# Transposing both feed-forward weight matrices with DMA transposes from the ScalarE queue instead of TensorE transposes through PSUM

A Trainium2 kernel in raw Bass, reviewed for correctness before it was run.

## The reference

~~~python
import numpy as np
import jax
import jax.numpy as jnp
def _softmax(x, axis=-1):
    return jax.nn.softmax(x, axis=axis)
def _gelu(x):
    return jax.nn.gelu(x, approximate=True)
def _silu(x):
    return jax.nn.silu(x)
def _sigmoid(x):
    return jax.nn.sigmoid(x)
def _layernorm(x, axis=-1, eps=1e-05):
    m = jnp.mean(x, axis=axis, keepdims=True)
    v = jnp.var(x, axis=axis, keepdims=True)
    return (x - m) / jnp.sqrt(v + eps)
def _scatter_add(tgt, idx, src, axis=0):
    return tgt.at[idx].add(src)
def _segment_sum(src, seg, n):
    return jax.ops.segment_sum(src, seg, n)
kernel_name = 'mk_adaln_ffn_d2_seqx_r4_490808'
def setup_inputs(seed: int=0):
    np.random.seed(seed)
    _w = jnp.asarray
    def _rec_inputs():
        import jax
        import jax.numpy as jnp
        _rk = jax.random.key(seed)
        x = -0.000125 + 0.9999 * jax.random.normal(jax.random.fold_in(_rk, 1), (64, 64, 1024), jnp.float32)
        _lenS = 64 - jax.random.randint(jax.random.fold_in(_rk, 7), (64,), 0, max(1, 64 // 4) + 1, jnp.int32)
        _lenS2 = 64 - jax.random.randint(jax.random.fold_in(_rk, 8), (64,), 0, max(1, 64 // 4) + 1, jnp.int32)
        cond_128 = 0.0061147 + 1.02565 * jax.random.normal(jax.random.fold_in(_rk, 11), (64, 128), jnp.float32)
        fside_S_0 = -0.022604 + 0.987366 * jax.random.normal(jax.random.fold_in(_rk, 12), (64,), jnp.float32)
        return (x, cond_128, fside_S_0)
    x, cond_128, fside_S_0 = _rec_inputs()
    def _L0_cond_setup():
        import jax, jax.numpy as jnp
        import numpy as np
        K = 8
        T = 1.0
        D_EMBD = 128
        IN_C = 64
        OUT_C = 64
        BS = 32
        H = 1024
        HID = 128
        key = jax.random.key(seed)
        ks = jax.random.split(key, 10)
        s = lambda fan_in: 1.0 / np.sqrt(fan_in)
        return {'x': jax.random.normal(ks[0], (BS, IN_C, H), dtype=jnp.float32), 'embedding': jax.random.normal(ks[1], (BS, D_EMBD), dtype=jnp.float32), 'W0': jax.random.normal(ks[2], (D_EMBD, HID), dtype=jnp.float32) * s(D_EMBD), 'b0': jnp.zeros((HID,), dtype=jnp.float32), 'W1': jax.random.normal(ks[3], (HID, HID), dtype=jnp.float32) * s(HID), 'b1': jnp.zeros((HID,), dtype=jnp.float32), 'W2': jax.random.normal(ks[4], (HID, K), dtype=jnp.float32) * s(HID), 'b2': jnp.zeros((K,), dtype=jnp.float32), 'weight': jax.random.normal(ks[5], (K, OUT_C, IN_C, 1), dtype=jnp.float32) * s(IN_C), 'bias_k': jax.random.normal(ks[6], (K, OUT_C), dtype=jnp.float32) * 0.1}
    _L0_cond_all = _L0_cond_setup()
    _L0_cond_in = {k: v for k, v in _L0_cond_all.items() if k in ('W0', 'b0', 'W1', 'b1', 'W2', 'b2', 'weight', 'bias_k')}
    del _L0_cond_all
    def _L0_ffn_setup():
        import jax, jax.numpy as jnp
        import numpy as np
        FP8_MAX = 448.0
        def quantize_tensorwise(x):
            amax = jnp.max(jnp.abs(x))
            inv_scale = jnp.maximum(amax, jnp.asarray(1e-12, x.dtype)) / FP8_MAX
            q = (x / inv_scale).astype(jnp.float8_e4m3fn)
            return (q, inv_scale)
        key = jax.random.key(seed)
        k1, k2, k3 = jax.random.split(key, 3)
        x = jax.random.normal(k1, (4, 256, 1024), dtype=jnp.float32)
        weight = jax.random.normal(k2, (1024, 1024), dtype=jnp.float32) * 0.02
        bias = jax.random.normal(k3, (1024,), dtype=jnp.float32)
        return {'x': x, 'weight': weight, 'bias': bias}
    _L0_ffn_all = _L0_ffn_setup()
    _L0_ffn_in = {k: v for k, v in _L0_ffn_all.items() if k in ('weight', 'bias')}
    del _L0_ffn_all
    def _L1_cond_setup():
        import jax, jax.numpy as jnp
        import numpy as np
        from jax import lax
        N, C_IN, L = (32, 64, 1024)
        C_OUT, K, GROUPS = (64, 9, 4)
        C_DIM, PAD, STRIDE = (128, 4, 1)
        key = jax.random.key(seed)
        k1, k2, k3, k4, k5 = jax.random.split(key, 5)
        x = jax.random.normal(k1, (N, C_IN, L), dtype=jnp.float32)
        c = jax.random.normal(k2, (N, C_DIM), dtype=jnp.float32)
        weight = jax.random.normal(k3, (C_OUT, C_IN // GROUPS, K), dtype=jnp.float32)
        c_weight = jax.random.normal(k4, (C_OUT, C_DIM), dtype=jnp.float32)
        bias = jax.random.normal(k5, (C_OUT,), dtype=jnp.float32)
        return {'x': x, 'c': c, 'weight': weight, 'c_weight': c_weight, 'bias': bias}
    _L1_cond_all = _L1_cond_setup()
    _L1_cond_in = {k: v for k, v in _L1_cond_all.items() if k in ('weight', 'c_weight')}
    del _L1_cond_all
    def _L1_ffn_setup():
        import jax, jax.numpy as jnp
        import numpy as np
        NBITS = 4
        GROUP_SIZE = 128
        def _dequant(W_q, scale, zero):
            N, K = W_q.shape
            G = K // GROUP_SIZE
            Wg = W_q.reshape(N, G, GROUP_SIZE).astype(jnp.float16)
            Wd = (Wg - zero[:, :, None]) * scale[:, :, None]
            return Wd.reshape(N, K)
        key = jax.random.key(seed)
        k1, k2, k3, k4, k5 = jax.random.split(key, 5)
        B, S, K, N = (2, 512, 1024, 1024)
        G = K // GROUP_SIZE
        x = jax.random.normal(k1, (B, S, K), dtype=jnp.float16)
        W_q = jax.random.randint(k2, (N, K), 0, 2 ** NBITS, dtype=jnp.int32)
        scale = (jax.random.uniform(k3, (N, G), dtype=jnp.float32) * 0.01 + 0.001).astype(jnp.float16)
        zero = (jax.random.uniform(k4, (N, G), dtype=jnp.float32) * 2 ** NBITS).astype(jnp.float16)
        bias = jax.random.normal(k5, (N,), dtype=jnp.float16)
        return {'x': x, 'W_q': W_q, 'scale': scale, 'zero': zero, 'bias': bias}
    _L1_ffn_all = _L1_ffn_setup()
    _L1_ffn_in = {k: v for k, v in _L1_ffn_all.items() if k in ('W_q', 'scale', 'zero', 'bias')}
    del _L1_ffn_all
    return {'x': x, 'cond_128': cond_128, 'fside_S_0': fside_S_0, 'L0_cond_W0': _L0_cond_in['W0'], 'L0_cond_b0': _L0_cond_in['b0'], 'L0_cond_W1': _L0_cond_in['W1'], 'L0_cond_b1': _L0_cond_in['b1'], 'L0_cond_W2': _L0_cond_in['W2'], 'L0_cond_b2': _L0_cond_in['b2'], 'L0_cond_weight': _L0_cond_in['weight'], 'L0_cond_bias_k': _L0_cond_in['bias_k'], 'L0_ffn_weight': _L0_ffn_in['weight'], 'L0_ffn_bias': _L0_ffn_in['bias'], 'L1_cond_weight': _L1_cond_in['weight'], 'L1_cond_c_weight': _L1_cond_in['c_weight'], 'L1_ffn_W_q': _L1_ffn_in['W_q'], 'L1_ffn_scale': _L1_ffn_in['scale'], 'L1_ffn_zero': _L1_ffn_in['zero'], 'L1_ffn_bias': _L1_ffn_in['bias']}
def reference(x, cond_128, fside_S_0, L0_cond_W0, L0_cond_b0, L0_cond_W1, L0_cond_b1, L0_cond_W2, L0_cond_b2, L0_cond_weight, L0_cond_bias_k, L0_ffn_weight, L0_ffn_bias, L1_cond_weight, L1_cond_c_weight, L1_ffn_W_q, L1_ffn_scale, L1_ffn_zero, L1_ffn_bias):
    import jax
    import jax.numpy as jnp
    def _L0_cond_ref(x, embedding, W0, b0, W1, b1, W2, b2, weight, bias_k):
        import jax, jax.numpy as jnp
        import numpy as np
        K = 8
        T = 1.0
        D_EMBD = 128
        IN_C = 64
        OUT_C = 64
        BS = 32
        H = 1024
        HID = 128
        h = jax.nn.gelu(embedding @ W0 + b0, approximate=False)
        h = jax.nn.gelu(h @ W1 + b1, approximate=False)
        att = jax.nn.softmax((h @ W2 + b2) / T, axis=-1)
        agg_w = jnp.einsum('bk,koi->boi', att, weight[..., 0])
        agg_b = att @ bias_k
        out = jnp.einsum('boi,bih->boh', agg_w, x) + agg_b[:, :, None]
        return out
    def _L0_ffn_ref(x, weight, bias):
        import jax, jax.numpy as jnp
        import numpy as np
        FP8_MAX = 448.0
        def quantize_tensorwise(x):
            amax = jnp.max(jnp.abs(x))
            inv_scale = jnp.maximum(amax, jnp.asarray(1e-12, x.dtype)) / FP8_MAX
            q = (x / inv_scale).astype(jnp.float8_e4m3fn)
            return (q, inv_scale)
        out_shape = (*x.shape[:-1], weight.shape[0])
        xm = x.reshape(-1, x.shape[-1])
        fp8_x, x_inv_scale = quantize_tensorwise(xm)
        fp8_wt, w_inv_scale = quantize_tensorwise(weight.T)
        acc = jnp.matmul(fp8_x.astype(jnp.float32), fp8_wt.astype(jnp.float32))
        out = acc * (x_inv_scale * w_inv_scale) + bias.astype(jnp.float32)
        return out.reshape(out_shape).astype(x.dtype)
    def _L1_cond_ref(x, c, weight, c_weight, bias):
        import jax, jax.numpy as jnp
        import numpy as np
        from jax import lax
        N, C_IN, L = (32, 64, 1024)
        C_OUT, K, GROUPS = (64, 9, 4)
        C_DIM, PAD, STRIDE = (128, 4, 1)
        out = lax.conv_general_dilated(x, weight, window_strides=(STRIDE,), padding=[(PAD, PAD)], dimension_numbers=('NCH', 'OIH', 'NCH'), feature_group_count=GROUPS)
        ctx = jnp.einsum('nd,od->no', c, c_weight)
        out = out + ctx[:, :, None] + bias[None, :, None]
        return out
    def _L1_ffn_ref(x, W_q, scale, zero, bias):
        import jax, jax.numpy as jnp
        import numpy as np
        NBITS = 4
        GROUP_SIZE = 128
        def _dequant(W_q, scale, zero):
            N, K = W_q.shape
            G = K // GROUP_SIZE
            Wg = W_q.reshape(N, G, GROUP_SIZE).astype(jnp.float16)
            Wd = (Wg - zero[:, :, None]) * scale[:, :, None]
            return Wd.reshape(N, K)
        W = _dequant(W_q, scale, zero)
        out = jnp.einsum('bsk,nk->bsn', x, W)
        return out + bias
    x = x + _L0_ffn_ref(_L0_cond_ref(x, cond_128, L0_cond_W0, L0_cond_b0, L0_cond_W1, L0_cond_b1, L0_cond_W2, L0_cond_b2, L0_cond_weight, L0_cond_bias_k), L0_ffn_weight, L0_ffn_bias)
    x = x + _L1_ffn_ref(_L1_cond_ref(x, cond_128, L1_cond_weight, L1_cond_c_weight, fside_S_0), L1_ffn_W_q, L1_ffn_scale, L1_ffn_zero, L1_ffn_bias)
    return x
_drawn_inputs = setup_inputs
def setup_inputs(seed=0):
    import zlib
    import numpy as np
    out = dict(_drawn_inputs(seed))
    spreads = {'L0_cond_b0': (0.0, 0.8), 'L0_cond_b1': (0.0, 2.0), 'L0_cond_b2': (0.0, 2.0)}
    factors = {'L0_cond_W0': 5.959,
     'L0_cond_W1': 5.412,
     'L0_cond_W2': 5.12,
     'L0_cond_bias_k': 8.0,
     'L1_ffn_bias': 7.382}
    for name, (base, spread) in spreads.items():
        noise = np.random.default_rng([zlib.crc32(name.encode()), seed]).standard_normal(out[name].shape)
        drawn = base * np.exp(spread * noise) if base else spread * noise
        out[name] = jnp.asarray(drawn.astype(out[name].dtype))
    for name, factor in factors.items():
        out[name] = (out[name] * factor).astype(out[name].dtype)
    return out
~~~

## The kernel before

This version passed the check below.

Parts that the change does not touch are left out, as marked.

~~~python
import concourse.bass as bass
from concourse import mybir
from contextlib import ExitStack
def adaln_ffn_kernel(nc, x, cond, fside, cw0, cb0, cw1, cb1, cw2, cb2, cwk, cbk,
                     f0w, f0b, convw, ctxw, f1q, f1s, f1z, f1b, out):
    fp32, bf16, fp16, i32 = mybir.dt.float32, mybir.dt.bfloat16, mybir.dt.float16, mybir.dt.int32
    ALU, ACT, AX = mybir.AluOpType, mybir.ActivationFunctionType, mybir.AxisListType
    B, C, L = x.shape
    P = 128
    T = B * C // P
    NB = P // C
    K = cwk.shape[0]
    D = cond.shape[1]
    CG, TAPS = convw.shape[1], convw.shape[2]
    G = C // CG
    R8 = P // CG
    S = L // R8
    PAD = TAPS // 2
    KT = L // P
    NG = f1s.shape[1]
    H = 512
    BG = NB * G
    SW = S + 2
    FP8_MAX, FP8_STEP = 448.0, 2.0 ** 20
    FP8_LEAST = 1.5 * 2.0 ** -6 * FP8_STEP
    assert (T, KT, R8, S, BG, D, L) == (32, 8, 8, 128, 8, P, 2 * H)
    x_t = x.rearrange("(t b) c l -> t (b c) l", b=NB)
    out_t = out.rearrange("(t b) c l -> t (b c) l", b=NB)
    ctx = ExitStack()
    with ctx:
        def sb(name, shape, dt):
            return ctx.enter_context(nc.sbuf_tensor(name, shape, dt))
        def sem(name):
            return ctx.enter_context(nc.semaphore(name))
        row_bias_d = nc.dram_tensor("row_bias", (3, T, P), bf16, kind="Internal").ap()
        wkp_d = nc.dram_tensor("mixing_kernel_parts", (3, 3, K, C * C), bf16, kind="Internal").ap()
        split_d = nc.dram_tensor("split_rows", (2, P, R8 * SW * 2), fp16, kind="Internal").ap()
        Y = sb("Y", [P, (T + 2) * L], fp32)
        f0T = sb("f0T", [P, KT, L], bf16)
        f1T = sb("f1T", [P, KT, L], fp16)
        work = sb("work", [P, 7200], fp32)
        fixed = sb("fixed", [P, L], fp32)
        bias1 = sb("bias1", [P, L], fp16)
        taps16 = sb("taps16", [P, 2, 2, G, R8, CG], fp16)
        consts = sb("consts", [P, 96], fp32)
        ident = sb("ident", [P, P], fp32)
        stat = sb("stat", [P, 48], fp32)
        def slot(n, k=1):
            return Y[:, n * L:(n + k) * L]
        def slot_dyn(t):
            return Y[:, bass.ds(t * L, L)]
        def mix_src(q, par, b):
            return ps[q][par * C:(par + 1) * C, :].rearrange("p (j t b) -> p b t j", t=T, b=NB)[:, b]
        def mix_dst(q, par, b):
            o = b * C + 16 * q + par
            return mixw[b * C:(b + 1) * C, :, o:o + 15:2]
        def held(eng, value):
            return value if isinstance(value, int) else eng.snap(value)
        def w0c_dyn(r, k):
            return f1T[:, r, k * P:(k + 1) * P].bitcast(bf16)
        def w1c_dyn(n, k):
            base = Y[:, W1C_SLOT * L:(W1C_SLOT + 4) * L].bitcast(fp16)
            return base[:, bass.ds(n * L + R8 - 1 - k, S, R8)]
        def mixw_dyn(t):
            return work[:, bass.ds(t * P, P)]
        mixw = work[:, 0:T * P].rearrange("p (t m) -> p t m", t=T)
        xring = [slot(0), slot(1), work[:, T * P:T * P + L], work[:, T * P + L:T * P + 2 * L]]
        KP = 9 * K
        wkp9 = Y[0:KP, 3 * L:5 * L].bitcast(bf16)
        KC = P // K
        KF = C * C // KC
        wkf, wkr = slot(5)[:, 0:KF], slot(5)[:, KF:2 * KF]
        wkp = Y[:, 5 * L + 2 * KF:6 * L].bitcast(bf16)[:, 0:3 * KF].rearrange("p (e f) -> p e f", e=3)
        attp = Y[0:B, 6 * L:6 * L + 64].bitcast(bf16)[:, 0:KP].rearrange("p (j i k) -> p j i k", j=3, i=3)
        attr = Y[0:B, 6 * L + 64:6 * L + 64 + K]
        attpT = Y[0:KP, 6 * L + 128:6 * L + 160].bitcast(bf16)
        tapsf = slot(13).rearrange("p (o w) -> p o w", w=2 * R8)
        mlp = slot(9)
        W0_SLOT, W1_SLOT, W1C_SLOT = 20, 28, 30
        w0f = slot(W0_SLOT, 8).rearrange("p (r l) -> p r l", r=R8)
        w1i = slot(W1_SLOT, 2).bitcast(i32).rearrange("p (n l) -> p n l", n=2)
        w1c = slot(W1C_SLOT, 4).bitcast(fp16).rearrange("p (n l) -> p n l", n=KT)
        w0c = f1T[:, :, :].bitcast(bf16)
        wz = [fixed[:, :], slot(33)]
        mw0, mw1 = mlp[:, 0:128], mlp[:, 128:256]
# ... lines 86 to 100 left out
        zs = bias1[:, 7 * P:8 * P]
        zero16, scale16 = zs[:, 0:KT * NG].rearrange("p (n g) -> p n g", g=NG), \
            zs[:, KT * NG:2 * KT * NG].rearrange("p (n g) -> p n g", g=NG)
        expo = work[:, 0:L]
        qT = [work[:, L + n * H:L + (n + 1) * H].bitcast(bf16).rearrange("p (k m) -> p k m", k=KT) for n in range(2)]
        o = 2 * L
        split = work[:, o:o + R8 * SW].bitcast(fp16).rearrange("p (r s e) -> p r s e", r=R8, e=2)
        o += R8 * SW
        convin = work[:, o:o + BG * SW].bitcast(fp16).rearrange("p (g s e) -> p g s e", g=BG, e=2)
        o += BG * SW
        wsum = work[:, o:o + L]
        o += L
        y1s = [work[:, o + n * L:o + (n + 1) * L].bitcast(fp16).rearrange("p (e k m) -> p e k m", e=2, k=KT)
               for n in range(2)]
        shifted = work[0:TAPS, o:o + L]
        assert o + 2 * L <= 7200
        ctxcol = consts[:, 0:T]
        window = consts[:, 32:32 + 2 * R8]
        windowp = consts[:, 48:64].bitcast(fp16).rearrange("p (e u) -> p e u", e=2)
        tapsum = consts[:, 64:64 + TAPS]
        tapsumT = work[0:TAPS, 6250:6250 + P]
        ones_h = work[:, 6180:6244].bitcast(fp16)
        amax_t = stat[:, 0:T + 1]
        part_max, w_part = stat[:, 40:41], stat[:, 33:34]
# ... lines 125 to 133 left out
        ones = work[0:1, 6400:6400 + P]
        ident_b = bias1[:, 0:P].bitcast(bf16)
        ident_h = bias1[:, P:2 * P]
        ones_b = bias1[0:3, 2 * P:3 * P].bitcast(bf16)
        rowb3 = bias1[0:3, 3 * P:7 * P].bitcast(bf16).rearrange("p (n m) -> p n m", n=4)
        ps = [ctx.enter_context(nc.psum_tensor(f"ps{n}", [P, H], fp32)) for n in range(8)]
# ... lines 140 to 147 left out
        mlp_ev = sem("mlp_ev")
        wk_parts = sem("wk_parts")
        wk_out = sem("wk_out")
        att_parts = sem("att_parts")
        attp_mm = sem("attp_mm")
        attp_ev = sem("attp_ev")
        mix_mm = sem("mix_mm")
        mix_even = sem("mix_even")
        mix_odd = sem("mix_odd")
        bias_parts = sem("bias_parts")
        w1_cast = sem("w1_cast")
        w1_step = sem("w1_step")
        rows_out = sem("rows_out")
        taps_split = sem("taps_split")
        w_red = sem("w_red")
        w_chain = sem("w_chain")
        w_pe = sem("w_pe")
        w_step = sem("w_step")
        w0v = sem("w0v")
        w0q = [sem("w0q_even"), sem("w0q_odd")]
        w1d = sem("w1d")
        wT_mm = sem("wT_mm")
        wT_ev = sem("wT_ev")
        mixed = sem("mixed")
        mixed_ev = sem("mixed_ev")
        mixed_red = sem("mixed_red")
        x_pe = sem("x_pe")
        x_step = sem("x_step")
        ctx_done = sem("ctx_done")
        tapsum_red = sem("tapsum_red")
        tapsum_made = sem("tapsum_made")
        tapsum_mm = sem("tapsum_mm")
        window_parts = sem("window_parts")
        wsum_mm = sem("wsum_mm")
        wsum_ev = sem("wsum_ev")
        shifted_mm = sem("shifted_mm")
        shifted_ev = sem("shifted_ev")
        fixed_mm = sem("fixed_mm")
        fixed_step = sem("fixed_step")
        ld_x2 = [sem(f"ld_x2_{n}") for n in range(2)]
        pads = sem("pads")
        wide_done = sem("wide_done")
        v_done = sem("v_done")
        q_step = sem("q_step")
# ... lines 192 to 207 left out
        def _(sp):
            col = lambda a: a.rearrange("(p a) -> p a", a=1)
            row = lambda a: a.rearrange("(a n) -> a n", a=1)
            sp.dma_start(wkf, cwk.rearrange("k (c o) i a -> (k c) (o i a)", c=KC)).then_inc(ld["wk"], 16)
            for dst, src in ((emb, cond), (mw0, cw0), (mb0, col(cb0)), (mw1, cw1), (mb1, col(cb1)), (mw2, cw2),
                             (rowb, row(cb2)), (mbk, cbk), (ctw[0:C, :], ctxw), (ctw[C:P, :], ctxw)):
                sp.dma_start(dst, src).then_inc(ld["mlp"], 16)
            f0_rows = f0w.rearrange("(r s) l -> s r l", r=R8)
            def load_f0(h):
# ... lines 217 to 235 left out
            def next_tile(t, n):
                settled()
                sp.wait_ge(mixed, 2 * t + 2)
                sp.dma_start(rowb3[:, n, :], row_bias_d[:, bass.ds(t + 4, 1), :]).then_inc(ld_rb[n], 16)
                sp.dma_start(xring[n], x_t[t + 4]).then_inc(ld_x[n], 16)
            def load_f1(row, n):
                sp.dma_start(w1i[:, n, :], f1q[bass.ds(row, P), :]).then_inc(ld_f1[n], 16)
            for t in range(12):
                next_tile(t, t % 4)
# ... lines 245 to 249 left out
                if t in (6, 8):
                    load_f1((t // 2 - 3) * P, t // 2 - 3)
            with sp.Fori(0, (KT - 2) // 2, 1) as i:
                for n in range(4):
                    next_tile(4 * i + 12 + n, n)
                    if n % 2 == 0:
                        settled()
                        sp.wait_ge(w1_cast, 2 * i + 1 + n // 2)
                        load_f1(2 * P * i + (2 + n // 2) * P, n // 2)
            for t in range(24, T - 4):
# ... lines 260 to 266 left out
            def turn(t, n, conv_read):
                both, back = held(sp, 2 * t + 2), held(sp, 16 * t + 16)
                if conv_read is not None:
                    conv_read = held(sp, conv_read)
                sp.wait_ge(lo_done, both)
                sp.dma_start(split_d[n], split.rearrange("p r s e -> p (r s e)")).then_inc(split_out, 16)
                sp.wait_ge(split_out, back)
                if conv_read is not None:
                    sp.wait_ge(conv_done, conv_read)
                sp.dma_start(convin.rearrange("p g s e -> p g (s e)"),
                             split_d[n].rearrange("(g c) (r f) -> (c r) g f", g=BG, r=R8)).then_inc(split_in, 16)
            sp.wait_ge(w0q[0], R8 // 2)
            sp.dma_start(fixed[:, :], row(f0b).to_broadcast([P, L])).then_inc(ld["b0"], 16)
            sp.wait_ge(mixed, 2 * T)
            for t in range(2):
                load_x(t, t)
            sp.wait_ge(w1d, KT)
            sp.dma_start(bias1[:, :], row(f1b).to_broadcast([P, L])).then_inc(ld["b1"], 16)
            def next_x(t, n):
                settled()
                sp.wait_ge(q_done, t + 1)
                load_x(t + 2, n)
            for t in range(3):
                turn(t, t % 2, 2 * t if t else None)
                next_x(t, t % 2)
            def phase2(t, n, more):
# ... lines 293 to 310 left out
        def _(pool):
            nc.gpsimd.memset(ident[:, :], 0.0).then_inc(zeroed, 1)
            nc.gpsimd.memset(ones, 1.0).then_inc(zeroed, 1)
            pool.wait_ge(zeroed, 2)
            nc.gpsimd.affine_select(out=ident[:, :], in_=ident[:, :], compare_op=ALU.not_equal, fill=1.0, base=0,
                                    pattern=[[-1, P]], channel_multiplier=1).then_inc(ident_made, 1)
            nc.gpsimd.memset(tapsf, 0.0).then_inc(zeroed, 1)
            nc.gpsimd.memset(ones_b, 1.0).then_inc(zeroed, 1)
            pool.wait_ge(zeroed, 3)
            for r in range(R8):
                q = (r + PAD) % R8
                pool.dma_start(tapsf[r::R8, :, R8 - 1 - q:R8 - 1 - q + TAPS],
                               convw.rearrange("o c k -> c o k")).then_inc(ld["taps"], 16)
            nc.gpsimd.memset(mixw, 0.0).then_inc(zeroed, 1)
            nc.gpsimd.memset(window, 0.0).then_inc(zeroed, 1)
            nc.gpsimd.memset(ones_h, 1.0).then_inc(zeroed, 1)
            win_src = f0b.rearrange("(s r) -> s r", r=R8)
            pool.wait_ge(zeroed, 6)
            pool.dma_start(window[:, PAD:PAD + R8], win_src).then_inc(ld["window"], 16)
            pool.dma_start(window[1:P, 0:PAD], win_src[0:P - 1, R8 - PAD:R8]).then_inc(ld["window"], 16)
            pool.dma_start(window[0:P - 1, PAD + R8:], win_src[1:P, 0:PAD]).then_inc(ld["window"], 16)
            grp = lambda a: a.rearrange("p (g k) -> p g k", g=NG)
            wide = lambda a: a.unsqueeze(2).to_broadcast([P, NG, L // NG])
            pool.wait_ge(ld["zs"], 32)
            for n in range(KT):
                if n < R8 // 2:
                    r = 2 * n
                    pool.wait_ge(w_chain, 3 * r + 3)
                    nc.gpsimd.tensor_tensor(w0c[:, r, :], w0f[:, r, :], wz[0], ALU.subtract).then_inc(w0q[0], 1)
                pool.wait_ge(w1_cast, n + 1)
                nc.gpsimd.tensor_tensor(grp(w1c[:, n, :]), grp(w1c[:, n, :]), wide(zero16[:, n, :]),
                                        ALU.subtract).then_inc(w1_step, 1)
                pool.wait_ge(w1_step, n + 1)
                nc.gpsimd.tensor_tensor(grp(w1c[:, n, :]), grp(w1c[:, n, :]), wide(scale16[:, n, :]),
                                        ALU.mult).then_inc(w1d, 1)
            pool.wait_ge(x_step, 4)
            nc.gpsimd.memset(split, 0.0).then_inc(pads, 1)
        @block.scalar
        def _(act):
            for b in range(NB):
                act.dma_start(convraw[b * C:(b + 1) * C], convw).then_inc(ld["convw"], 16)
                act.dma_start(fcol[b * C:(b + 1) * C, :], fside.rearrange("(p a) -> p a", a=1)).then_inc(ld["convw"], 16)
            act.wait_ge(ident_made, 1)
            nc.scalar.copy(ident_b, ident[:, :]).then_inc(ident_cast, 1)
            nc.scalar.copy(ident_h, ident[:, :]).then_inc(ident_cast, 1)
            nc.scalar.activation(gelu_probe, ident[:, 0:1], ACT.Gelu).then_inc(ident_cast, 1)
            act.wait_ge(mlp_mm, 1)
            nc.scalar.copy(embT, ps[0][:, 0:B]).then_inc(mlp_ev, 1)
            act.wait_ge(mlp_mm, 2)
            nc.scalar.copy(ctwT, ps[7][:, 0:P]).then_inc(mlp_ev, 1)
            act.wait_ge(ld["mlp"], 160)
            act.wait_ge(mlp_mm, 3)
# ... lines 363 to 367 left out
            act.wait_ge(mlp_mm, 6)
            nc.scalar.copy(attT, ps[4][0:K, 0:B]).then_inc(mlp_ev, 1)
            act.wait_ge(attp_mm, 1)
            nc.scalar.copy(attpT, ps[1][:, :].bitcast(bf16)[0:KP, 0:B]).then_inc(attp_ev, 1)
            act.wait_ge(mlp_mm, 7)
            nc.scalar.copy(mixb, ps[5][0:B, 0:C]).then_inc(mlp_ev, 1)
            act.wait_ge(mlp_mm, 8)
            act.wait_ge(ld["convw"], 64)
            for b in range(NB):
                r = slice(b * C, (b + 1) * C)
                nc.scalar.activation(ctxcol[r, :], ps[6][r, 0:B].rearrange("p (t b) -> p b t", b=NB)[:, b],
                                     ACT.Identity, bias=fcol[r, :]).then_inc(ctx_done, 1)
            act.wait_ge(tapsum_mm, 1)
            nc.scalar.copy(tapsumT, ps[4][0:TAPS, 0:P]).then_inc(tapsum_made, 1)
            act.wait_ge(zeroed, 5)
            for q in range(4):
                act.wait_ge(mix_mm, q + 1)
                for b in range(NB):
                    ev = nc.scalar.copy(mix_dst(q, 0, b), mix_src(q, 0, b))
                ev.then_inc(mix_even, 1)
            def keep_mixed(t, m):
                for h in range(2):
                    act.wait_ge(mixed, 2 * t + h + 1)
                    nc.scalar.copy(Y[:, bass.ds((t + 2) * L + h * H, H)], ps[2 * m + h][:, :]).then_inc(mixed_ev, 1)
            def keep_turned(m, dst, dt, at):
                act.wait_ge(wT_mm, at + 1)
                pb = ps[4 + m][:, :].bitcast(dt).rearrange("p (k q) -> p k q", k=KT)
                nc.scalar.copy(dst, pb).then_inc(wT_ev, 1)
            def scale_w0(r):
                wr = Y[:, bass.ds((r + W0_SLOT) * L, L)]
                nc.scalar.activation(wr, wr, ACT.Copy, scale=w_mul).then_inc(w0v, 1)
            def cast_w1(n):
                act.wait_ge(ld_f1[n % 2], 16 * (n // 2) + 16)
                nc.scalar.copy(w1c[:, n, :], w1i[:, n % 2, :]).then_inc(w1_cast, 1)
            with act.Fori(0, 10 - 1, 2) as i:
                for m in range(2):
                    keep_mixed(i + m, m)
            act.wait_ge(w_step, 3)
            scale_w0(0)
            keep_mixed(10, 0)
            scale_w0(1)
            act.wait_ge(taps_split, 4)
            for t in range(11, 16):
                keep_mixed(t, t % 2)
                scale_w0(t - 9)
                if t % 2:
                    cast_w1((t - 11) // 2)
            for r in range(R8):
                if r >= 2:
                    act.wait_ge(w0q[r % 2], r // 2)
                keep_mixed(16 + r, r % 2)
                if r == 0:
                    scale_w0(7)
                keep_turned(r % 4, f0T[:, :, r * P:(r + 1) * P], bf16, r)
                if r % 2:
                    cast_w1(3 + r // 2)
            for n in range(KT - 1):
                if n == 2:
                    act.wait_ge(w1_cast, KT)
                keep_mixed(24 + n, n % 2)
                keep_turned(n % 4, f1T[:, :, n * P:(n + 1) * P], fp16, KT + n)
                if n == 1:
                    cast_w1(7)
            keep_turned(3, f1T[:, :, 7 * P:8 * P], fp16, 2 * KT - 1)
            keep_mixed(T - 1, 1)
            def scaled(t):
                act.wait_ge(q_done, t)
                nc.scalar.activation(expo, slot_dyn(t + 2), ACT.Copy, scale=x_wide).then_inc(wide_done, 1)
                nc.scalar.activation(slot_dyn(t + 2), slot_dyn(t + 2), ACT.Copy, scale=x_mul).then_inc(v_done, 1)
            def hi(t):
                v = slot_dyn(t).rearrange("p (s r) -> p r s", r=R8)
                both = held(act, 2 * t + 2)
                act.wait_ge(x1_done, both)
                for h in range(2):
                    if h == 0:
                        act.wait_ge(split_out, 16 * t)
                    r = slice(4 * h, 4 * h + 4)
                    nc.scalar.copy(split[:, r, h:h + S, 0], v[:, r, :]).then_inc(hi_done, 1)
            def yhi(t, n):
                for b in range(NB):
                    act.wait_ge(conv_done, 2 * t + b + 1)
                    nc.scalar.copy(y1s[n][:, 0, :, b * C:(b + 1) * C].rearrange("p r (g a) -> p g r a", g=G),
                                   ps[4 + b][:, :].rearrange("p (g r a) -> p g r a", g=G, r=R8)).then_inc(yhi_done, 1)
            def keep_sums(h):
                act.wait_ge(wsum_mm, h + 1)
                nc.scalar.copy(wsum[:, h * H:(h + 1) * H], ps[6 + h][:, :]).then_inc(wsum_ev, 1)
                act.wait_ge(shifted_mm, h + 1)
                nc.scalar.copy(shifted[:, h * H:(h + 1) * H], ps[2 + h][0:TAPS, :]).then_inc(shifted_ev, 1)
            act.wait_ge(wide_done, 1)
            nc.scalar.activation(slot(2), slot(2), ACT.Copy, scale=x_mul).then_inc(v_done, 1)
# ... lines 458 to 475 left out
            yhi(T - 1, 1)
        def round_offset(dve, src, z, step, n0):
            nc.vector.tensor_scalar(z.bitcast(i32), src.bitcast(i32), 0x7F800000, 0x00400000,
                                    ALU.bitwise_and, ALU.bitwise_or).then_inc(step, 1)
            dve.wait_ge(step, n0 + 1)
            nc.vector.tensor_scalar(z, z, 1.5 * 2.0 ** -6, FP8_STEP, ALU.max, ALU.mult).then_inc(step, 1)
            dve.wait_ge(step, n0 + 2)
            nc.vector.tensor_tensor(src, src, z, ALU.add).then_inc(step, 1)
        def round_e4m3(dve, src, z, dst, step, n0, done):
            round_offset(dve, src, z, step, n0)
            dve.wait_ge(step, n0 + 3)
            nc.vector.tensor_tensor(dst, src, z, ALU.subtract).then_inc(done, 1)
        @block.vector
        def _(dve):
# ... lines 490 to 503 left out
            dve.wait_ge(mlp_ev, 7)
            nc.vector.tensor_scalar(att, ex, rinv, None, ALU.mult).then_inc(mlp_ev, 1)
            thrice = lambda a: a.unsqueeze(1).to_broadcast([B, 3, K])
            dve.wait_ge(mlp_ev, 8)
            nc.vector.tensor_copy(attp[:, :, 0, :], thrice(att)).then_inc(att_parts, 1)
# ... lines 509 to 513 left out
            nc.vector.tensor_tensor(attp[:, :, 2, :], thrice(attr), attp[:, :, 1, :], ALU.subtract)\
                .then_inc(att_parts, 1)
            def scales(vmax, inv, mul, src, step, n0):
                nc.vector.tensor_scalar(vmax, src, 1e-12, None, ALU.max).then_inc(step, 1)
                dve.wait_ge(step, n0 + 1)
                nc.vector.tensor_scalar(inv, vmax, 1.0 / FP8_MAX, None, ALU.mult).then_inc(step, 1)
                dve.wait_ge(step, n0 + 2)
                nc.vector.reciprocal(mul, inv).then_inc(step, 1)
# ... lines 522 to 539 left out
            def largest_mixed(t):
                dve.wait_ge(mixed_ev, 2 * t + 2)
                nc.vector.tensor_reduce(stat[:, bass.ds(t, 1)], slot_dyn(t + 2), AX.X, ALU.max,
                                        apply_absolute_value=True).then_inc(mixed_red, 1)
            dve.wait_ge(zeroed, 5)
# ... lines 545 to 572 left out
            for r in range(R8):
                if r >= 2:
                    dve.wait_ge(w0q[r % 2], r // 2)
                dve.wait_ge(w0v, r + 1)
                if r % 2:
# ... lines 578 to 595 left out
            scales(x_max, x_inv, x_mul, ps[7][:, 128:129], x_step, 0)
            nc.vector.tensor_scalar(x_wide, x_mul, FP8_STEP, None, ALU.mult).then_inc(x_step, 1)
            nc.vector.tensor_scalar(acc_neg, x_inv, w_inv, -1.0, ALU.mult, ALU.mult).then_inc(x_step, 1)
            dve.wait_ge(x_step, 4)
            nc.vector.tensor_scalar(expo, slot(2), x_wide, None, ALU.mult).then_inc(wide_done, 1)
            def offset(t):
                dve.wait_ge(wide_done, t + 1)
# ... lines 603 to 608 left out
            def quantise(t, n):
                dve.wait_ge(q_step, 2 * t + 2)
                nc.vector.scalar_tensor_tensor(out=qT[n].rearrange("p k m -> p (k m)"), in0=expo, scalar=FP8_LEAST,
                                               in1=slot_dyn(t + 2), op0=ALU.max, op1=ALU.subtract).then_inc(q_done, 1)
            def residual0(t, n, ge):
                dve.wait_ge(ld_x2[n], ge)
                for h in range(2):
                    dve.wait_ge(f0_done, 2 * t + h + 1)
# ... lines 617 to 627 left out
            def ylo(t, n):
                for b in range(NB):
                    dve.wait_ge(yhi_done, 2 * t + b + 1)
                    part = lambda e: y1s[n][:, e, :, b * C:(b + 1) * C].rearrange("p r (g a) -> p g r a", g=G)
                    nc.vector.tensor_tensor(part(1), ps[4 + b][:, :].rearrange("p (g r a) -> p g r a", g=G, r=R8),
                                            part(0), ALU.subtract).then_inc(ylo_done, 1)
            def residual1(t, h):
                dve.wait_ge(f1_done, 2 * t + h + 1)
                v = Y[:, bass.ds(t * L + h * H, H)]
                nc.vector.tensor_tensor(v, ps[2 + h][:, :], v, ALU.add).then_inc(res_done, 1)
            def seed(t, h, first=False):
                if not first:
                    dve.wait_ge(res_done, 2 * t - 1 + h)
                c = slice(h * H, (h + 1) * H)
                nc.vector.scalar_tensor_tensor(out=ps[2 + h][:, :], in0=wsum[:, c], scalar=ctxcol[:, bass.ds(t, 1)],
                                               in1=fixed[:, c], op0=ALU.mult, op1=ALU.add).then_inc(seeded, 1)
            def fixed_part(h):
# ... lines 645 to 677 left out
            seed(1, 0)
            def step(t, n, ge, more=True):
                residual1(t - 3, 1)
                if more:
                    offset(t + 1)
                seed(t - 2, 1)
                residual0(t, n, ge)
                if more:
                    quantise(t + 1, 1 - n)
# ... lines 687 to 704 left out
            residual1(T - 1, 1)
        @block.tensor
        def _(pe):
            mm = nc.tensor.matmul
            pe.wait_ge(ident_made, 1)
            pe.wait_ge(ld["mlp"], 160)
            nc.tensor.transpose(ps[0][:, 0:B], emb, ident[0:B, 0:B]).then_inc(mlp_mm, 1)
            nc.tensor.transpose(ps[7][:, 0:P], ctw, ident[:, :]).then_inc(mlp_mm, 1)
            pe.wait_ge(mlp_ev, 1)
            mm(ps[1][:, 0:B], mw0, embT, start=True, stop=True).then_inc(mlp_mm, 1)
# ... lines 715 to 719 left out
            pe.wait_ge(mlp_ev, 8)
            nc.tensor.transpose(ps[4][0:K, 0:B], att, ident[0:B, 0:B]).then_inc(mlp_mm, 1)
            pe.wait_ge(ident_cast, 1)
            pe.wait_ge(att_parts, 4)
            nc.tensor.transpose(ps[1][:, :].bitcast(bf16)[0:KP, 0:B], attp.rearrange("p j i k -> p (j i k)"),
                                ident_b[0:B, 0:B]).then_inc(attp_mm, 1)
            pe.wait_ge(mlp_ev, 9)
            mm(ps[5][0:B, 0:C], attT, mbk, start=True, stop=True).then_inc(mlp_mm, 1)
            mm(ps[6][:, 0:B], ctwT, embT, start=True, stop=True).then_inc(mlp_mm, 1)
            pe.wait_ge(tapsum_red, 1)
            nc.tensor.transpose(ps[4][0:TAPS, 0:P], tapsum, ident[:, :]).then_inc(tapsum_mm, 1)
            pe.wait_ge(ld["wkp"], 16)
            pe.wait_ge(attp_ev, 1)
            for q in range(4):
                for j in range(8):
                    o2 = 8 * q + j
                    last = mm(ps[q][:, j * B:(j + 1) * B], wkp9[:, o2 * 2 * C:(o2 + 1) * 2 * C],
                              attpT, start=True, stop=True)
                last.then_inc(mix_mm, 1)
            pe.wait_ge(ctx_done, 2)
            def keep_clock(count, lhsT, rhs):
# ... lines 741 to 745 left out
            pe.wait_ge(zeroed, 5)
            def mixed_products(t, n, h, first=False):
                m = n % 2
                if not first:
                    pe.wait_ge(mixed_ev, 2 * t + h - 3)
                for k in range(4):
                    j = 4 * h + k
                    mm(ps[2 * m + h][:, k * P:(k + 1) * P], xring[n][:, j * P:(j + 1) * P],
                       mixw_dyn(t), start=(k == 0), stop=False, skip_group_check=True)
            def mixed_bias(n, h):
                mm(ps[2 * (n % 2) + h][:, :].rearrange("p (k m) -> p k m", m=P), ones_b,
                   rowb3[:, n, :].unsqueeze(1).to_broadcast([3, H // P, P]), start=False, stop=True,
                   skip_group_check=True).then_inc(mixed, 1)
            def mixed_tile(t, n, ge, between=None):
                pe.wait_ge(ld_x[n], ge)
                pe.wait_ge(ld_rb[n], ge)
                for h in range(2):
                    mixed_products(t, n, h)
                    mixed_bias(n, h)
                    if h == 0 and between is not None:
                        between()
            def turned(m, dt, src, idt, at, ready, ge):
                pe.wait_ge(ready, ge)
                if at is not None:
                    pe.wait_ge(wT_ev, at)
                pb = ps[4 + m][:, :].bitcast(dt)
                for k in range(KT):
                    last = nc.tensor.transpose(pb[:, k * P:(k + 1) * P], src(k), idt)
                last.then_inc(wT_mm, 1)
            def turned0(r):
                turned(r % 4, bf16, lambda k: w0c_dyn(r, k), ident_b, r - 3 if r > 3 else None, w0q[r % 2],
                       r // 2 + 1)
            def turned1(n):
                turned(n % 4, fp16, lambda k: w1c_dyn(n, k), ident_h, KT + n - 3, w1d, n + 1)
            for n in range(2):
                pe.wait_ge(ld_x[n], 16)
                for h in range(2):
                    mixed_products(n, n, h, first=True)
            for n in range(2):
                pe.wait_ge(ld_rb[n], 16)
                for h in range(2):
                    mixed_bias(n, h)
            with pe.Fori(2, 10 - 3, 4) as i:
                for k in range(4):
                    mixed_tile(i + k, (2 + k) % 4, 4 * i + (8 if k < 2 else 24))
            pe.wait_ge(w_red, 5)
            nc.tensor.transpose(ps[7][0:1, 0:P], w_part, ident[:, :]).then_inc(w_pe, 1)
            def spread_w_max():
                pe.wait_ge(w_red, 6)
                mm(ps[7][:, 128:129], ones, w_all, start=True, stop=True).then_inc(w_pe, 1)
            mixed_tile(10, 2, 48, spread_w_max)
            for t in range(11, 16):
                mixed_tile(t, t % 4, 16 * (t // 4) + 16)
            pe.wait_ge(ident_cast, 2)
            pe.wait_ge(w_step, 3)
            for r in range(R8):
                mixed_tile(16 + r, r % 4, 16 * (r // 4) + 80)
                turned0(r)
            for n in range(KT - 1):
                mixed_tile(24 + n, n % 4, 16 * (n // 4) + 112)
                turned1(n)
            turned1(KT - 1)
            mixed_tile(T - 1, 3, 128)
            pe.wait_ge(mixed_red, T + 2)
            pe.wait_ge(wT_ev, 2 * KT)
            nc.tensor.transpose(ps[7][0:1, 0:P], part_max, ident[:, :]).then_inc(x_pe, 1)
            pe.wait_ge(mixed_red, T + 3)
            mm(ps[7][:, 128:129], ones, x_all, start=True, stop=True).then_inc(x_pe, 1)
            pe.wait_ge(taps_split, 4)
            pe.wait_ge(window_parts, 2)
            pe.wait_ge(zeroed, 7)
            def ffn0(t, n, first=False):
                pe.wait_ge(q_done, t + 1)
                for h in range(2):
                    if not first:
                        pe.wait_ge(x1_done, 2 * t - 1 + h)
                    for k in range(KT):
                        last = mm(ps[h][:, :], qT[n][:, k, :], f0T[:, k, h * H:(h + 1) * H],
                                  start=(k == 0), stop=(k == KT - 1))
                    last.then_inc(f0_done, 1)
            def conv(t, first=False):
                pe.wait_ge(split_in, 16 * t + 16)
                for b in range(NB):
                    if not first:
                        pe.wait_ge(ylo_done, 2 * t - 1 + b)
                    for g in range(G):
                        parts = [(xp, wp, h) for xp, wp in ((0, 0), (0, 1), (1, 0)) for h in range(2)]
                        for j, (xp, wp, h) in enumerate(parts):
                            last = mm(ps[4 + b][:, g * P:(g + 1) * P], convin[:, b * G + g, h:h + S, xp],
                                      taps16[:, wp, h, g].rearrange("p r a -> p (r a)"),
                                      start=(j == 0), stop=(j == len(parts) - 1))
                    last.then_inc(conv_done, 1)
            def ffn1(t, n, h):
                pe.wait_ge(ylo_done, 2 * t + 2)
                pe.wait_ge(seeded, 2 * t + 1 + h)
                for e in range(2):
                    for k in range(KT):
                        last = mm(ps[2 + h][:, :], y1s[n][:, e, k, :], f1T[:, k, h * H:(h + 1) * H],
                                  start=False, stop=(e == 1 and k == KT - 1), skip_group_check=True)
                last.then_inc(f1_done, 1)
            def weight_sums(h):
                c = slice(h * H, (h + 1) * H)
                for k in range(KT):
                    last = mm(ps[6 + h][:, :], ones_h, f1T[:, k, c], start=(k == 0), stop=(k == KT - 1))
                last.then_inc(wsum_mm, 1)
                for e in range(2):
                    for k in range(KT):
                        last = mm(ps[2 + h][0:TAPS, :], windowp[:, e, R8 - 1 - k:R8 - 1 - k + TAPS], f1T[:, k, c],
                                  start=(e == 0 and k == 0), stop=(e == 1 and k == KT - 1))
                last.then_inc(shifted_mm, 1)
            ffn0(0, 0, True)
            weight_sums(0)
# ... lines 858 to 864 left out
            def step(t, n, first=False):
                if not first:
                    ffn0(t, n)
                ffn1(t - 2, n, 0)
# ... lines 869 to 880 left out
_INS = ['x', 'cond_128', 'fside_S_0', 'L0_cond_W0', 'L0_cond_b0', 'L0_cond_W1', 'L0_cond_b1', 'L0_cond_W2',
        'L0_cond_b2', 'L0_cond_weight', 'L0_cond_bias_k', 'L0_ffn_weight', 'L0_ffn_bias', 'L1_cond_weight',
        'L1_cond_c_weight', 'L1_ffn_W_q', 'L1_ffn_scale', 'L1_ffn_zero', 'L1_ffn_bias']
def kernel(**inputs):
# ... lines 885 to 890 left out
    for name in _INS:
        a = _np.ascontiguousarray(inputs[name])
        arrays[f"in_{name}_dram"] = a
        args.append(nc.dram_tensor(f"in_{name}_dram", a.shape, _mybir.dt.from_np(a.dtype), kind="ExternalInput").ap())
    out = nc.dram_tensor("out_dram", inputs['x'].shape, _mybir.dt.float32, kind="ExternalOutput").ap()
    adaln_ffn_kernel(nc, *args, out)
    return _run(nc, [arrays], core_ids=[0]).results[0]["out_dram"]
~~~

## The change

The change takes 128 weight transposes off TensorE and their PSUM evacuations off ScalarE. Each quantised or dequantised 128-row block goes from `w0c` or `w1c` straight into `f0T` or `f1T` by one `dma_start_transpose`, counted on `turned_in`. The int4 weight is laid out tap-phase-major when it is cast, so each transpose reads a contiguous row. The group broadcast on GpSimd and the waits that protect reused slots follow the new layout.

~~~diff
--- before.py
+++ after.py
@@ -55,13 +55,8 @@
             o = b * C + 16 * q + par
             return mixw[b * C:(b + 1) * C, :, o:o + 15:2]
         def held(eng, value):
             return value if isinstance(value, int) else eng.snap(value)
-        def w0c_dyn(r, k):
-            return f1T[:, r, k * P:(k + 1) * P].bitcast(bf16)
-        def w1c_dyn(n, k):
-            base = Y[:, W1C_SLOT * L:(W1C_SLOT + 4) * L].bitcast(fp16)
-            return base[:, bass.ds(n * L + R8 - 1 - k, S, R8)]
         def mixw_dyn(t):
             return work[:, bass.ds(t * P, P)]
         mixw = work[:, 0:T * P].rearrange("p (t m) -> p t m", t=T)
         xring = [slot(0), slot(1), work[:, T * P:T * P + L], work[:, T * P + L:T * P + 2 * L]]
@@ -165,10 +160,9 @@
         w_step = sem("w_step")
         w0v = sem("w0v")
         w0q = [sem("w0q_even"), sem("w0q_odd")]
         w1d = sem("w1d")
-        wT_mm = sem("wT_mm")
-        wT_ev = sem("wT_ev")
+        turned_in = sem("turned_in")
         mixed = sem("mixed")
         mixed_ev = sem("mixed_ev")
         mixed_red = sem("mixed_red")
         x_pe = sem("x_pe")
@@ -328,10 +322,10 @@
             pool.wait_ge(zeroed, 6)
             pool.dma_start(window[:, PAD:PAD + R8], win_src).then_inc(ld["window"], 16)
             pool.dma_start(window[1:P, 0:PAD], win_src[0:P - 1, R8 - PAD:R8]).then_inc(ld["window"], 16)
             pool.dma_start(window[0:P - 1, PAD + R8:], win_src[1:P, 0:PAD]).then_inc(ld["window"], 16)
-            grp = lambda a: a.rearrange("p (g k) -> p g k", g=NG)
-            wide = lambda a: a.unsqueeze(2).to_broadcast([P, NG, L // NG])
+            grp = lambda a: a.rearrange("p (k g u) -> p k g u", k=KT, g=NG)
+            wide = lambda a: a.unsqueeze(1).unsqueeze(3).to_broadcast([P, KT, NG, S // NG])
             pool.wait_ge(ld["zs"], 32)
             for n in range(KT):
                 if n < R8 // 2:
                     r = 2 * n
@@ -388,18 +382,21 @@
             def keep_mixed(t, m):
                 for h in range(2):
                     act.wait_ge(mixed, 2 * t + h + 1)
                     nc.scalar.copy(Y[:, bass.ds((t + 2) * L + h * H, H)], ps[2 * m + h][:, :]).then_inc(mixed_ev, 1)
-            def keep_turned(m, dst, dt, at):
-                act.wait_ge(wT_mm, at + 1)
-                pb = ps[4 + m][:, :].bitcast(dt).rearrange("p (k q) -> p k q", k=KT)
-                nc.scalar.copy(dst, pb).then_inc(wT_ev, 1)
+            def turn_w0(r):
+                act.wait_ge(w0q[r % 2], r // 2 + 1)
+                act.dma_start_transpose(out=f0T[:, :, r * P:(r + 1) * P], in_=w0c[:, r, :]).then_inc(turned_in, 16)
+            def turn_w1(n):
+                act.wait_ge(w1d, n + 1)
+                act.dma_start_transpose(out=f1T[:, :, n * P:(n + 1) * P], in_=w1c[:, n, :]).then_inc(turned_in, 16)
             def scale_w0(r):
                 wr = Y[:, bass.ds((r + W0_SLOT) * L, L)]
                 nc.scalar.activation(wr, wr, ACT.Copy, scale=w_mul).then_inc(w0v, 1)
             def cast_w1(n):
                 act.wait_ge(ld_f1[n % 2], 16 * (n // 2) + 16)
-                nc.scalar.copy(w1c[:, n, :], w1i[:, n % 2, :]).then_inc(w1_cast, 1)
+                nc.scalar.copy(w1c[:, n, :].rearrange("p (k s) -> p k s", k=KT),
+                               w1i[:, n % 2, :].rearrange("p (s k) -> p k s", k=KT)).then_inc(w1_cast, 1)
             with act.Fori(0, 10 - 1, 2) as i:
                 for m in range(2):
                     keep_mixed(i + m, m)
             act.wait_ge(w_step, 3)
@@ -417,19 +414,24 @@
                     act.wait_ge(w0q[r % 2], r // 2)
                 keep_mixed(16 + r, r % 2)
                 if r == 0:
                     scale_w0(7)
-                keep_turned(r % 4, f0T[:, :, r * P:(r + 1) * P], bf16, r)
+                turn_w0(r)
                 if r % 2:
                     cast_w1(3 + r // 2)
             for n in range(KT - 1):
                 if n == 2:
                     act.wait_ge(w1_cast, KT)
+                if n >= 4:
+                    act.wait_ge(turned_in, 16 * (R8 + 2 * (n - 4) + 2))
                 keep_mixed(24 + n, n % 2)
-                keep_turned(n % 4, f1T[:, :, n * P:(n + 1) * P], fp16, KT + n)
+                if n == 0:
+                    act.wait_ge(turned_in, 16 * R8)
+                turn_w1(n)
                 if n == 1:
                     cast_w1(7)
-            keep_turned(3, f1T[:, :, 7 * P:8 * P], fp16, 2 * KT - 1)
+            turn_w1(KT - 1)
+            act.wait_ge(turned_in, 32 * KT)
             keep_mixed(T - 1, 1)
             def scaled(t):
                 act.wait_ge(q_done, t)
                 nc.scalar.activation(expo, slot_dyn(t + 2), ACT.Copy, scale=x_wide).then_inc(wide_done, 1)
@@ -763,21 +765,8 @@
                     mixed_products(t, n, h)
                     mixed_bias(n, h)
                     if h == 0 and between is not None:
                         between()
-            def turned(m, dt, src, idt, at, ready, ge):
-                pe.wait_ge(ready, ge)
-                if at is not None:
-                    pe.wait_ge(wT_ev, at)
-                pb = ps[4 + m][:, :].bitcast(dt)
-                for k in range(KT):
-                    last = nc.tensor.transpose(pb[:, k * P:(k + 1) * P], src(k), idt)
-                last.then_inc(wT_mm, 1)
-            def turned0(r):
-                turned(r % 4, bf16, lambda k: w0c_dyn(r, k), ident_b, r - 3 if r > 3 else None, w0q[r % 2],
-                       r // 2 + 1)
-            def turned1(n):
-                turned(n % 4, fp16, lambda k: w1c_dyn(n, k), ident_h, KT + n - 3, w1d, n + 1)
             for n in range(2):
                 pe.wait_ge(ld_x[n], 16)
                 for h in range(2):
                     mixed_products(n, n, h, first=True)
@@ -799,16 +788,13 @@
             pe.wait_ge(ident_cast, 2)
             pe.wait_ge(w_step, 3)
             for r in range(R8):
                 mixed_tile(16 + r, r % 4, 16 * (r // 4) + 80)
-                turned0(r)
             for n in range(KT - 1):
                 mixed_tile(24 + n, n % 4, 16 * (n // 4) + 112)
-                turned1(n)
-            turned1(KT - 1)
             mixed_tile(T - 1, 3, 128)
             pe.wait_ge(mixed_red, T + 2)
-            pe.wait_ge(wT_ev, 2 * KT)
+            pe.wait_ge(turned_in, 32 * KT)
             nc.tensor.transpose(ps[7][0:1, 0:P], part_max, ident[:, :]).then_inc(x_pe, 1)
             pe.wait_ge(mixed_red, T + 3)
             mm(ps[7][:, 128:129], ones, x_all, start=True, stop=True).then_inc(x_pe, 1)
             pe.wait_ge(taps_split, 4)
~~~

## The check

The check is the build for the chip, then a run in the instruction-level simulator with its race detector on. The run must end, and the outputs must be finite and agree with the reference within bounds. The ways it can end:

A. it passes
B. a data race: two accesses to the same memory (SBUF, PSUM or DRAM) that nothing orders, a PSUM bank conflict among them
C. a semaphore race: a wait that different increments can meet, or an increment or clear that is not ordered with a wait and can change what the wait sees
D. deadlock or hang: instructions wait on each other for ever, whether the build finds the cycle, the simulator stops, or the run times out
E. NaN or inf turns up in an output or on the way
F. wrong values: finite, but they differ from the reference by more than the check allows
G. a read of memory that was never written or still holds another tile's data, or an access out of bounds
H. the build refuses the kernel: no space, an operand or instruction that the hardware rules do not allow, or a check of the builder such as low-precision accumulation
I. the chip stops the program with an error

## The review, before the run

**Operands.** Both transposes move 2-byte data, `[128, 1024]` into `[128, 8, 128]`, at 256-byte offsets, from the ACT queue. The constraints in the Trainium skill's page "DMA: Bandwidth & Descriptors" are met. Only ACT transposes, so there is no second transposing stream. The builder's handling of a 3-D output cannot be seen here.

**`w0c` to `f0T`.** `turn_w0(r)` waits `w0q[r % 2] >= r // 2 + 1`, the exact producer count from GpSimd or VectorE. Safe.

**`f1T` reuse.** `w0c` is `f1T` viewed as bf16, and the w1 transposes overwrite it. At `n == 0` ACT waits `16 * R8` = 128 with exactly eight DMAs issued, so only full completion satisfies it. Safe.

**Slots 20–29.** `keep_mixed` into slots 20–27 still follows `w0q`, with rows 6 and 7 covered by the waits in `turn_w0`. Slots 28 and 29 follow `w1_cast >= KT`. `cast_w1(6)` writes slot 33 (`wz[1]`) only after `turn_w0(7)` has waited for `w0q[1] >= 4`. Safe.

**PE and bias buffer.** PE waits `32 * KT` = 256, the total of sixteen DMAs, before it uses the weights. `bias1` is reloaded after `mixed` reaches 64 and `w1d` reaches 8. Safe.

**Progress.** `cast_w1(7)` runs at `n == 1`, before any turn that needs `w1d` 8. No cycle found.

**GpSimd broadcast.** With l = 8s + k, the quantisation group is l // 128 = s // 16. The new `(k g u)` view with u = 16 agrees.

**Slots 30–33, the least trusted place.** `w1c` rows 0 and 1 live in slot 30, which `keep_mixed(28)` overwrites at n = 4. The guard is `act.wait_ge(turned_in, 16 * (R8 + 2 * (n - 4) + 2))`.
- At n = 4 it waits for 160, but 8 + 4 = 12 transposes are already issued, worth up to 192.
- At n = 5 it waits for 192 with 13 issued, worth 208.
- At n = 6 it waits for 224 with 14 issued, worth 224. This one is exact.
- The last wait, 256 for 16, is also exact.

At n = 4, increments from w1 transposes 2 and 3 can stand in for missing increments from 0 and 1. The same skill page says completions on one issuing engine are not FIFO and that two in-flight DMAs sharing a semaphore make such a count ambiguous. ACT could then overwrite slot 30 while a transpose still reads it.

No other wait closes this. `w1d` orders only the inputs of the transposes, and `mixed` concerns only PE. The visible older code avoids the pattern, with `ld_x[n]`, `ld_rb[n]` and `ld_x2[n]` per ring slot and `ld["mlp"]` awaited only at its full 160. A detector that checks increments against waits should stop here, before any output is compared.

**Layout of w1, a second fault.** The removed `w1c_dyn` read columns `R8 - 1 - k + 8s`, so `f1T[s, k]` held column 8s + 7 − k. The new cast, `"p (s k) -> p k s"`, puts column 8s + k there. `weight_sums` still pairs `f1T[:, k, c]` with `windowp[:, e, R8 - 1 - k:...]`, which needs the reversed order.

The convolution agrees with the old order. The tap offsets `R8 - 1 - q` give output phase 7 − r, and `yhi` copies r unreversed. So `ffn1` would multiply phase 7 − k of the activation by phase k of the weight. If the run reaches the comparison, the values are grossly wrong.

**Numerics.** Quantisation and dequantisation arithmetic is otherwise unchanged, and nothing points to NaN.

The open question is whether the run stops at the ambiguous count or reaches the wrong output. Checks on the waits come earlier.

A 3%, B 7%, C 51%, D 2%, E 1%, F 29%, G 1%, H 5%, I 1%

Forecast: C

## The result

The version failed with a semaphore race.

~~~text
SemaphoreRace: Activation (I-741) waits for semaphore $149 turned_in >= 160, which can be met by Activation (I-718) (incremented it to 144), Activation (I-724) (incremented it to 160) and also by Activation (I-733) (incremented it to 176), Activation (I-739) (incremented it to 192): on hardware the wait may pass after either.
~~~

## The repair

A later version passed the same check. Against the failing version:

~~~diff
--- before.py
+++ after.py
@@ -155,19 +155,20 @@
         rows_out = sem("rows_out")
         taps_split = sem("taps_split")
         w_red = sem("w_red")
         w_chain = sem("w_chain")
         w_pe = sem("w_pe")
         w_step = sem("w_step")
         w0v = sem("w0v")
         w0q = [sem("w0q_even"), sem("w0q_odd")]
         w1d = sem("w1d")
-        turned_in = sem("turned_in")
+        w0_turned = sem("w0_turned")
+        w1_turned = [sem(f"w1_turned{n}") for n in range(4)]
         mixed = sem("mixed")
         mixed_ev = sem("mixed_ev")
         mixed_red = sem("mixed_red")
         x_pe = sem("x_pe")
         x_step = sem("x_step")
         ctx_done = sem("ctx_done")
         tapsum_red = sem("tapsum_red")
         tapsum_made = sem("tapsum_made")
         tapsum_mm = sem("tapsum_mm")
@@ -379,29 +380,29 @@
                 for b in range(NB):
                     ev = nc.scalar.copy(mix_dst(q, 0, b), mix_src(q, 0, b))
                 ev.then_inc(mix_even, 1)
             def keep_mixed(t, m):
                 for h in range(2):
                     act.wait_ge(mixed, 2 * t + h + 1)
                     nc.scalar.copy(Y[:, bass.ds((t + 2) * L + h * H, H)], ps[2 * m + h][:, :]).then_inc(mixed_ev, 1)
             def turn_w0(r):
                 act.wait_ge(w0q[r % 2], r // 2 + 1)
-                act.dma_start_transpose(out=f0T[:, :, r * P:(r + 1) * P], in_=w0c[:, r, :]).then_inc(turned_in, 16)
+                act.dma_start_transpose(out=f0T[:, :, r * P:(r + 1) * P], in_=w0c[:, r, :]).then_inc(w0_turned, 16)
             def turn_w1(n):
                 act.wait_ge(w1d, n + 1)
-                act.dma_start_transpose(out=f1T[:, :, n * P:(n + 1) * P], in_=w1c[:, n, :]).then_inc(turned_in, 16)
+                act.dma_start_transpose(out=f1T[:, :, n * P:(n + 1) * P], in_=w1c[:, n, :]).then_inc(w1_turned[n % 4], 16)
             def scale_w0(r):
                 wr = Y[:, bass.ds((r + W0_SLOT) * L, L)]
                 nc.scalar.activation(wr, wr, ACT.Copy, scale=w_mul).then_inc(w0v, 1)
             def cast_w1(n):
                 act.wait_ge(ld_f1[n % 2], 16 * (n // 2) + 16)
                 nc.scalar.copy(w1c[:, n, :].rearrange("p (k s) -> p k s", k=KT),
-                               w1i[:, n % 2, :].rearrange("p (s k) -> p k s", k=KT)).then_inc(w1_cast, 1)
+                               w1i[:, n % 2, :].rearrange("p (s k) -> p k s", k=KT)[:, ::-1, :]).then_inc(w1_cast, 1)
             with act.Fori(0, 10 - 1, 2) as i:
                 for m in range(2):
                     keep_mixed(i + m, m)
             act.wait_ge(w_step, 3)
             scale_w0(0)
             keep_mixed(10, 0)
             scale_w0(1)
             act.wait_ge(taps_split, 4)
             for t in range(11, 16):
@@ -416,27 +417,29 @@
                 if r == 0:
                     scale_w0(7)
                 turn_w0(r)
                 if r % 2:
                     cast_w1(3 + r // 2)
             for n in range(KT - 1):
                 if n == 2:
                     act.wait_ge(w1_cast, KT)
                 if n >= 4:
-                    act.wait_ge(turned_in, 16 * (R8 + 2 * (n - 4) + 2))
+                    for k in (2 * n - 8, 2 * n - 7):
+                        act.wait_ge(w1_turned[k % 4], 16 * (k // 4) + 16)
                 keep_mixed(24 + n, n % 2)
                 if n == 0:
-                    act.wait_ge(turned_in, 16 * R8)
+                    act.wait_ge(w0_turned, 16 * R8)
                 turn_w1(n)
                 if n == 1:
                     cast_w1(7)
             turn_w1(KT - 1)
-            act.wait_ge(turned_in, 32 * KT)
+            for k in (6, 7):
+                act.wait_ge(w1_turned[k % 4], 32)
             keep_mixed(T - 1, 1)
             def scaled(t):
                 act.wait_ge(q_done, t)
                 nc.scalar.activation(expo, slot_dyn(t + 2), ACT.Copy, scale=x_wide).then_inc(wide_done, 1)
                 nc.scalar.activation(slot_dyn(t + 2), slot_dyn(t + 2), ACT.Copy, scale=x_mul).then_inc(v_done, 1)
             def hi(t):
                 v = slot_dyn(t).rearrange("p (s r) -> p r s", r=R8)
                 both = held(act, 2 * t + 2)
                 act.wait_ge(x1_done, both)
@@ -787,19 +790,21 @@
                 mixed_tile(t, t % 4, 16 * (t // 4) + 16)
             pe.wait_ge(ident_cast, 2)
             pe.wait_ge(w_step, 3)
             for r in range(R8):
                 mixed_tile(16 + r, r % 4, 16 * (r // 4) + 80)
             for n in range(KT - 1):
                 mixed_tile(24 + n, n % 4, 16 * (n // 4) + 112)
             mixed_tile(T - 1, 3, 128)
             pe.wait_ge(mixed_red, T + 2)
-            pe.wait_ge(turned_in, 32 * KT)
+            pe.wait_ge(w0_turned, 16 * R8)
+            for k in range(4):
+                pe.wait_ge(w1_turned[k], 32)
             nc.tensor.transpose(ps[7][0:1, 0:P], part_max, ident[:, :]).then_inc(x_pe, 1)
             pe.wait_ge(mixed_red, T + 3)
             mm(ps[7][:, 128:129], ones, x_all, start=True, stop=True).then_inc(x_pe, 1)
             pe.wait_ge(taps_split, 4)
             pe.wait_ge(window_parts, 2)
             pe.wait_ge(zeroed, 7)
             def ffn0(t, n, first=False):
                 pe.wait_ge(q_done, t + 1)
                 for h in range(2):
~~~

## Which parts matter

Each of these was run through the same check:

- only the part of the repair at lines 398 to 398 (from `w1i[:, n % 2, :].rearrange("p (s k) -> p k s", k=KT)).then_inc(w1_cast`) of the failing version: failed with a semaphore race, as before
- the repair without its part at lines 398 to 398 (from `w1i[:, n % 2, :].rearrange("p (s k) -> p k s", k=KT)).then_inc(w1_cast`) of the failing version: gave wrong values ("output 0 (64, 64, 1024): relative error 2.078e-01 (under 2e-2 is asked for); farthest at (57, 18, 901): 61.56455993652344 for -118.07038116455078")

## Why

**The fault.** One semaphore, `turned_in`, counts all sixteen DMA transposes, 16 increments each. The guard that lets ACT reuse the `w1c` slots asks for a count that transposes other than the two it needs can supply:

`act.wait_ge(turned_in, 16 * (R8 + 2 * (n - 4) + 2))`

**The arithmetic.** The eight `turn_w0` transposes bring `turned_in` to 128. At `n == 0`, ACT waits for `16 * R8` = 128 with exactly those eight issued, so that wait has one meaning. `turn_w1(0)` to `turn_w1(3)` then carry the count to 144, 160, 176 and 192.

At n = 4 the guard asks for 16 * (8 + 0 + 2) = 160. It is meant to say that w1 transposes 0 and 1 have finished, but 2 and 3 are also in flight. The four increments in the message match these four transposes: I-718 to 144, I-724 to 160, I-733 to 176 and I-739 to 192. The wait, I-741, can be met by increments from the last two while one of the first two is unfinished.

The wait protects `keep_mixed(28, 0)`. That call writes `Y` at slot t + 2 = 30, and slot 30 holds `w1c` rows 0 and 1, the sources of those two transposes.

The n = 5 wait has the same form: it asks for 192 with thirteen transposes issued, worth 208. The message does not reach it. The n = 6 wait (224 with fourteen issued) and the final waits for 256 each equal everything issued.

**What removes it.** The repair gives the w1 transposes `w1_turned[n % 4]` and makes ACT wait for the particular transposes `2 * n - 8` and `2 * n - 7`.
- At n = 4, semaphores 0 and 1 must reach 16, and each has had one transpose issued on it.
- At n = 5, semaphores 2 and 3 must reach 16.
- At n = 6, semaphores 0 and 1 must reach 32. Their second transposes, 4 and 5, were issued only after the waits for 16.
- Before `keep_mixed(T - 1, 1)`, semaphores 2 and 3 must reach 32.

No `w1_turned` semaphore has two transposes in flight, and `w0_turned`, which can have eight, is awaited only at its total of 128, so each wait means what it says. This is a cure. PE's waits for 128 on `w0_turned` and 32 on each `w1_turned[k]` cover the totals.

By the counts, giving w0 a semaphore of its own is not what removes the ambiguity, because the wait for 128 was already exact. The repair with w0 and w1 still sharing was not run, nor were fewer than four w1 semaphores.

**A second fault.** The added `[:, ::-1, :]` in `cast_w1` has nothing to do with the message: alone, it left the semaphore race as before. It is still needed. The repair without it gave wrong values, with relative error 2.078e-01.

The removed `w1c_dyn` read columns `R8 - 1 - k + 8s`, while the new cast put column 8s + k at position k. `weight_sums` still pairs `f1T[:, k, c]` with `R8 - 1 - k` in the window. The reversal restores the old order. It does not disturb the zero and scale broadcast, because columns 8s to 8s + 7 lie in one group of 128.

**Not settled.** The runs do not show whether slot 30 is ever overwritten early under the simulator's timing. Nor do they show how much of the numerical error each consumer of `f1T` contributes.

## On a chip

Yes, it could: ACT may overwrite slot 30 while a transpose is still reading it, which could put wrong weights into `f1T`, and nothing in the code printed would report it; how often is not shown. This rests on the code and on the Trainium skill's page "DMA: Bandwidth & Descriptors", which says completions on one issuing engine are not FIFO and reports stale data on trn2 when two DMAs in flight shared a semaphore. The reversed order within `f1T` is a plain wrong value and does not depend on timing.

## The review in hindsight

The forecast was right, and so was the cause. The deciding step was to set each wait on `turned_in` against the number of transposes already issued, not only against the number wanted: "At n = 4 it waits for 160, but 8 + 4 = 12 transposes are already issued, worth up to 192." The tool message gives the same two counts, 160 and 192. The review then looked for another wait that might order the slot and found that `w1d` and `mixed` do not.

It also found the second fault by comparing the removed index `R8 - 1 - k + 8s` with the new rearrange. The run of the repair without the reversal confirmed that fault as wrong values. It ranked the two correctly by noting that a check on waits stops the run before outputs are compared.

Part of its account of the convolution's output order depends on how `taps16` is filled, which is not printed. The conclusion did not need that part, because `weight_sums` shows the mismatch by itself.

## What to carry to other kernels

When work moves from an in-order engine to DMAs, recheck every wait on a partial count. Compare the threshold with the total that can have been issued before the wait passes, by whichever engine issues the DMAs; if that is more than the wait asks for, a later DMA can help satisfy it, unless it is issued only after its issuer has waited for the earlier DMAs that the wait counts. Use one semaphore per in-flight slot and issue on it again after the wait for its earlier DMA, or wait for everything that can have been issued on the semaphore. When a strided read is replaced by a layout made earlier, write out which element lands at each index before and after, and check every reader that still assumes the old order.
